# A change to a kernel

A Trainium2 kernel in raw Bass. Each change is traced through the code before it is run; then its result is given, and at the end why.

## The kernel

This version passes the check below. Parts that the changes do not touch are left out, as marked.

~~~python
from contextlib import ExitStack
import numpy as np
import concourse.bass as bass
import concourse.mybir as mybir
F32 = mybir.dt.float32
U32 = mybir.dt.uint32
ALU = mybir.AluOpType
ACT = mybir.ActivationFunctionType
AX = mybir.AxisListType.X
P = 128
BATCH, SEQ = 4, 1024
TOK = BATCH * SEQ
TILE = 512
TILES = TOK // TILE
# ... lines 15 to 18 left out
        self.at = {}
# ... lines 20 to 22 left out
class Engine:
# ... lines 24 to 32 left out
    def name_last(self, *label):
        key = (self.layer, *label)
        assert key not in self.found.at, key
        self.found.at[key] = (self.layer, self.name, tuple(self.loops), self.n)
    def did(self, label=None):
        self.n += 1
        if label is not None:
            self.name_last(*(label if isinstance(label, tuple) else (label,)))
        return self.sems[self.layer, self.name], 1
    def loaded(self, label=None):
        self.n += 15
        return self.did(label)[0], 16
    def last(self):
        return self._value(self.layer, self.name, tuple(self.loops), self.n, 0, None)
    def after(self, *label, back=0, of=None, layer=None):
        key = (layer or self.layer, *label)
        if self.known is None:
            return self.sems[layer or self.layer, self.name], 1
        return self._value(*self.known.at[key], back, of)
    def _value(self, layer, name, loops, n, back, of):
# ... lines 53 to 60 left out
        for loop in loops:
            per, turns = self.known.per[layer, name, loop]
# ... lines 63 to 67 left out
    def turns(self, loop, count, also=()):
        return _Turns(self, loop, count, also)
    def everything(self, layer):
        if self.known is None:
# ... lines 72 to 78 left out
        at = self.fori.__enter__()
# ... lines 80 to 87 left out
            e.n = base + per * self.count
            del e.loops[self.loop]
def tok(t):
    return slice(t * TILE, (t + 1) * TILE)
# ... lines 92 to 103 stand in the diff
QBLK, HID = 16, 352
LAYERS = ["cells", "coupling", "recurrence", "binary", "scan", "fp4", "rwkv", "entry", "local", "exit"]
def constants():
    c = {}
    i = np.arange(P)
    c["ident"] = np.eye(P)
    c["mean"] = np.full((P, P), 1.0 / P)
    c["block32"] = (i[:, None] // 32 == i[None] // 32) * 1.0
    c["negblock32"] = -c["block32"]
# ... lines 113 to 129 left out
    at, n = {}, 0
    for name, a in parts.items():
        at[name] = (n, a.shape[1], a.shape[0])
# ... lines 133 to 144 left out
def layouts(i):
# ... lines 146 to 170 left out
    w["binary"] = {"w": i["L1_ffn_weights"].T, "scale": col(i["L1_ffn_scale"]), "bias": col(i["L1_ffn_bias"])}
# ... lines 172 to 178 left out
class Ring:
# ... lines 180 to 182 left out
    def restart(self, phase="", per_turn=None):
        self.phase, self.per_turn, self.filled, self.drained = phase, per_turn, 0, 0
class Core:
    def __init__(self, nc, ctx, ins, out, places, known, found, layers):
        self.nc, self.ins, self.out, self.layers = nc, ins, out, layers
        self.sems = {(a, e): ctx.enter_context(nc.semaphore(f"{a}_{e}_done"))
                     for a in ["setup", *LAYERS] for e in ("tensor", "scalar", "vector", "pool", "sync")}
        self.sems.update({(a, e): ctx.enter_context(nc.semaphore(f"{a}_{e}_landed"))
                          for a in ("entry", "local", "exit") for e in STREAMS})
        self.sems["setup", "sync_steps"] = ctx.enter_context(nc.semaphore("sync_steps"))
# ... lines 193 to 199 stand in the diff
        self.w_at = {k: at for k, (at, _) in places.items()}
        self.dram = ins
        self.wbuf = [sb("weights_even", [P, max(self.wsize[k] for k in LAYERS[0:7:2])]),
                     sb("weights_odd", [P, max(self.wsize[k] for k in [*LAYERS[1:7:2], "ffn"])])]
        self.small = sb("small", [P, 2048])
        self.small2 = sb("small2", [P, 512])
        self.half = ctx.enter_context(nc.sbuf_tensor("constants_bf16", [P, P + 2 * 4 * 64], mybir.dt.bfloat16))
        self.heads = sb("heads", [P, 160])
        ps = ctx.enter_context(nc.psum_tensor("banks", [P, BANKS, TILE], F32))
        self.bank = [ps[:, n, :] for n in range(BANKS)]
        self.to_act = Ring("to_act", self.bank[0:4])
        self.to_dve = Ring("to_dve", self.bank[4:8])
        self.work = Work(self.bank[0:3])
    def c(self, name):
        at, n, rows = self.const_at[name]
        return self.const[0:rows, at:at + n]
    def w(self, layer, name, a=0, n=None):
        at, m, rows = self.w_at[layer][name]
        buf = self.wbuf[LAYERS.index(layer) % 2]
        return buf[0:rows, at + a:at + (m if n is None else a + n)]
    def fill(self, e, ring, implied=False):
        k, n = ring.filled, len(ring.banks)
        ring.filled += 1
# ... lines 223 to 235 left out
    def product(self, e, ring, pairs, rows=P, cols=TILE, implied=False):
        bank, label = self.fill(e, ring, implied)
        for n, (w, x) in enumerate(pairs):
            mm = self.nc.tensor.matmul(bank[0:rows, 0:cols], w, x, start=n == 0, stop=n == len(pairs) - 1)
        mm.then_inc(*e.did(label))
    def norm_pe(self, e, tag, src, sq, ready, centre=True, mean="mean"):
# ... lines 242 to 248 left out
    def norm_act(self, e, tag, src, sq, ready, eps, centre=True):
# ... lines 250 to 264 left out
    def norm_dve(self, e, tag, src, sq, dst, ready, scale=None, centre=True):
# ... lines 266 to 272 left out
        for t in range(TILES):
            e.eng.wait_ge(*e.after(tag, "rstd", t))
            if scale is None:
                self.nc.vector.tensor_tensor(dst[:, tok(t)], src[:, tok(t)], sq[:, tok(t)], ALU.mult).then_inc(
                    *e.did((tag, "x", t)))
            else:
                self.nc.vector.scalar_tensor_tensor(dst[:, tok(t)], src[:, tok(t)], scale, sq[:, tok(t)],
# ... lines 280 to 282 left out
    def begin(self, e, layer, bias=0):
        before = "setup" if layer == self.layers[0] else self.layers[self.layers.index(layer) - 1]
        for sem, n in e.everything(before):
# ... lines 286 to 289 left out
            e.eng.wait_ge(*e.after("weights"))
def add_product(core, e, t, dst, x):
    bank, label = core.drain(e, core.to_dve)
    core.nc.vector.tensor_tensor(dst[:, tok(t)], x[:, tok(t)], bank, ALU.add).then_inc(*e.did(label))
# ... lines 294 to 311 stand in the diff
def seqtile(t):
    return t // 2, slice((t % 2) * TILE, (t % 2 + 1) * TILE)
def cells_tensor(core, e):
# ... lines 315 to 319 left out
    for t in range(TILES):
        pe.wait_ge(*e.after("xp", t))
    def per_sequence(weight):
        for h in range(2):
            bank, label = core.fill(e, core.to_dve)
            for b in range(BATCH):
                mm = nc.tensor.matmul(bank[32 * b:32 * b + 32, :], weight,
                                      u["xp"][:, b * SEQ + h * TILE:b * SEQ + (h + 1) * TILE],
                                      start=True, stop=True)
            mm.then_inc(*e.did(label))
    for n in range(BLK):
        per_sequence(w("wk", 32 * n, 32))
    for n in range(BLK):
        per_sequence(w("router32", 32 * n, 32))
    per_sequence(w("wq"))
# ... lines 335 to 411 stand in the diff
        core.product(e, core.to_dve, [(w("router32"), u["xp"][:, tok(t)])])
    for t in range(TILES):
        pe.wait_ge(*e.after("oexp", t))
        core.product(e, core.to_dve, [(core.c("sumn"), u["ex"][:, tok(t)])])
    for t in range(TILES):
        pe.wait_ge(*e.after("gated", t))
        core.product(e, core.to_dve, [(w("wout"), u["sq"][:, tok(t)])])
    core.norm_pe(e, "ln", core.b[1], core.b[2], ("y",))
    e.leave()
def cells_scalar(core, e):
    nc, act, u = core.nc, e.eng, cells_buffers(core)
    G = STEPS // 4
    core.begin(e, "cells", bias=256)
    for t in range(TILES):
        bank, label = core.drain(e, core.to_act)
        nc.scalar.activation(u["xp"][:, tok(t)], bank, ACT.Silu).then_inc(*e.did(label))
        core.found.at[("cells", "xp", t)] = core.found.at[("cells", *label)]
    for t in range(TILES):
        b, time = t // 2, t
        act.wait_ge(*e.after("k", t))
        nc.scalar.activation(u["tmp"][:, tok(t)], u["kn"][:, tok(t)], ACT.Square).then_inc(*e.did(("ksq", t)))
    for t in range(TILES):
# ... lines 434 to 471 stand in the diff
    for t in range(TILES):
        act.wait_ge(*e.after("oshift", t))
        nc.scalar.activation(u["ex"][:, tok(t)], u["ex"][:, tok(t)], ACT.Exp).then_inc(*e.did(("oexp", t)))
    core.norm_act(e, "ln", core.b[1], core.b[2], ("y",), "eps5")
# ... lines 476 to 482 stand in the diff
    dve.wait_ge(*e.last())
    nc.vector.tensor_tensor(rest, bias, core.half[:, 0:TILE], ALU.subtract).then_inc(*e.did())
    dve.wait_ge(*e.last())
    nc.vector.tensor_copy(core.half[32:64, 0:TILE], rest[32:64]).then_inc(*e.did())
    nc.vector.tensor_copy(core.half[64:P, 0:TILE], rest[64:P]).then_inc(*e.did())
    dve.wait_ge(*e.last())
    nc.vector.tensor_tensor(rest[64:P], rest[64:P], core.half[64:P, 0:TILE], ALU.subtract).then_inc(*e.did())
    dve.wait_ge(*e.last())
    nc.vector.tensor_copy(core.half[64:P, 0:TILE], rest[64:P]).then_inc(*e.did())
    nc.vector.memset(core.half[:, TILE:TILE + P], 0.0).then_inc(*e.did())
# ... lines 493 to 499 stand in the diff
        core.found.at[("cells", "k", t)] = core.found.at[("cells", *label)]
    for t in range(TILES):
        bank, label = core.drain(e, core.to_dve)
        nc.vector.tensor_copy(u["lg"][:, tok(t)], bank).then_inc(*e.did(label))
    for h in range(2):
        bank, label = core.drain(e, core.to_dve)
        qd = u["qd"][:, 0:TOK].rearrange("p (t b) -> p t b", b=BATCH)[:, h * TILE:(h + 1) * TILE, :]
        tt(qd, bank.unsqueeze(2).broadcast_to([P, TILE, BATCH]),
           core.c("own_seq").unsqueeze(1).broadcast_to([P, TILE, BATCH]), ALU.mult).then_inc(*e.did(label))
    chain = lambda: dve.wait_ge(*e.last())
    lg = u["lg"][:, 0:TOK].rearrange("p (n t) -> p n t", n=BLK)
    ex = u["ex"][:, 0:TOK].rearrange("p (n t) -> p n t", n=BLK)
    wt = u["wt"][:, 0:TOK].rearrange("p (n t) -> p n t", n=BLK)
    row = [u["sq"][:, n * SEQ:(n + 1) * SEQ] for n in range(BLK)]
    chain()
    for n in range(BLK):
        first = True
        for m in [m for m in range(BLK) if m != n]:
            op = ALU.is_ge if m < n else ALU.is_gt
            tt(row[0] if first else row[1], lg[:, m, :], lg[:, n, :], op).then_inc(*e.did())
            chain()
            if not first:
                tt(row[0], row[0], row[1], ALU.add).then_inc(*e.did())
                chain()
            first = False
# ... lines 525 to 532 left out
    for t in range(TILES):
        dve.wait_ge(*e.after("knorm", t))
        nc.vector.tensor_scalar(u["tmp"][:, tok(t)], u["tmp"][:, tok(t)], 1e-6, None, ALU.add).then_inc(*e.did())
# ... lines 536 to 538 left out
        tt(u["kn"][:, tok(t)], u["kn"][:, tok(t)], u["tmp"][:, tok(t)], ALU.mult).then_inc(*e.did())
    dve.wait_ge(*e.after("lexp"))
    for a, b_, c_ in ((0, ex[:, 0, :], ex[:, 1, :]), (1, ex[:, 2, :], ex[:, 3, :])):
# ... lines 542 to 546 left out
    tt(wt, wt, ex, ALU.mult).then_inc(*e.did())
    chain()
    tt(wt, wt, row[0].unsqueeze(1).broadcast_to([P, BLK, SEQ]), ALU.mult).then_inc(*e.did())
    chain()
    tt(row[1], wt[:, 0, :], wt[:, 1, :], ALU.add).then_inc(*e.did())
    tt(row[2], wt[:, 2, :], wt[:, 3, :], ALU.add).then_inc(*e.did())
# ... lines 553 to 556 left out
    chain()
    tt(wt, wt, row[1].unsqueeze(1).broadcast_to([P, BLK, SEQ]), ALU.mult).then_inc(*e.did())
    chain()
# ... lines 560 to 668 stand in the diff
        for n in range(1, BLK):
            bank, label = core.drain(e, core.to_dve)
            chain()
            tt(u["lg"][:, tok(t)], u["lg"][:, tok(t)], bank, ALU.max).then_inc(*e.did(label))
        bank, label = core.drain(e, core.to_dve)
        chain()
        tt(u["ex"][:, tok(t)], bank, u["lg"][:, tok(t)], ALU.subtract).then_inc(*e.did(label))
        core.found.at[("cells", "oshift", t)] = core.found.at[("cells", *label)]
    for t in range(TILES):
        bank, label = core.drain(e, core.to_dve)
        nc.vector.reciprocal(u["lg"][:, tok(t)], bank).then_inc(*e.did(label))
    for t in range(TILES):
        sq = u["sq"][:, tok(t)]
        dve.wait_ge(*e.after("osig", t))
        tt(u["tmp"][:, tok(t)], u["tmp"][:, tok(t)], sq, ALU.mult).then_inc(*e.did())
        tt(u["lg"][:, tok(t)], u["lg"][:, tok(t)], sq, ALU.mult).then_inc(*e.did())
        chain()
        tt(u["tmp"][:, tok(t)], u["tmp"][:, tok(t)], u["lg"][:, tok(t)], ALU.mult).then_inc(*e.did())
        chain()
        tt(sq, u["tmp"][:, tok(t)], u["ex"][:, tok(t)], ALU.mult).then_inc(*e.did(("gated", t)))
# ... lines 689 to 692 left out
def cells_pool(core, e):
    nc, pool, u = core.nc, e.eng, cells_buffers(core)
    core.begin(e, "cells", bias=256)
    full = lambda a: a.rearrange("p (n i) -> p n i", n=BLK)
# ... lines 697 to 710 stand in the diff
            if s == HALF_STEPS:
# ... lines 712 to 725 stand in the diff
    pe, b, sm = e.eng, core.b, core.small
    w = lambda *a: core.w("coupling", *a)
    core.begin(e, "coupling")
# ... lines 729 to 756 left out
        bank, label = core.drain(e, core.to_act)
# ... lines 758 to 772 left out
def coupling_vector(core, e):
    nc, dve, b, sm = core.nc, e.eng, core.b, core.small
    w = lambda *a: core.w("coupling", *a)
    chain = lambda: dve.wait_ge(*e.last())
# ... lines 777 to 787 left out
    for c in range(CYCLES):
        src = b[5] if c else core.x
# ... lines 790 to 843 left out
        bank, label = core.drain(e, core.to_act)
# ... lines 845 to 849 left out
        bank, label = core.drain(e, core.to_act)
# ... lines 851 to 868 left out
    tt, ts, stt = nc.vector.tensor_tensor, nc.vector.tensor_scalar, nc.vector.scalar_tensor_tensor
    w = lambda *a: core.w("recurrence", *a)
    chain = lambda: dve.wait_ge(*e.last())
# ... lines 872 to 876 left out
        at = s * SEQ
# ... lines 878 to 897 left out
        bank, label = core.drain(e, core.to_dve)
# ... lines 899 to 942 left out
        bank, label = core.drain(e, core.to_dve)
# ... lines 944 to 947 left out
        bank, label = core.drain(e, core.to_dve)
# ... lines 949 to 979 left out
    chain = lambda: dve.wait_ge(*e.last())
# ... lines 981 to 985 left out
        bank, label = core.drain(e, core.to_dve)
# ... lines 987 to 1017 left out
        bank, label = core.drain(e, core.to_act)
        nc.scalar.activation(b[0][:, tok(t)], bank, ACT.Identity, bias=w("bin_e")).then_inc(*e.did(label))
        bank, label = core.drain(e, core.to_act)
# ... lines 1021 to 1023 left out
        bank, label = core.drain(e, core.to_act)
# ... lines 1025 to 1031 left out
    chain = lambda: dve.wait_ge(*e.last())
# ... lines 1033 to 1043 left out
        bank, label = core.drain(e, core.to_dve)
# ... lines 1045 to 1050 left out
SLOT = 2048
def round_fp4(core, e, tag, mag, sign, out, other, n, weights_of_sign=True):
    nc, sm = core.nc, core.small
    tt, ts, stt = nc.vector.tensor_tensor, nc.vector.tensor_scalar, nc.vector.scalar_tensor_tensor
    chain = lambda: e.eng.wait_ge(*e.last())
# ... lines 1056 to 1058 left out
    spread = lambda a: a.unsqueeze(2).broadcast_to([P, k, QBLK])
# ... lines 1060 to 1086 left out
def fp4_buffers(core):
    b = core.b
    half = lambda a, g: a[:, g % 2 * SLOT:g % 2 * SLOT + SLOT]
# ... lines 1090 to 1095 left out
WCOLS = [("gate", 0), ("up", 3 * P), ("down", 6 * P)]
WTOT = 6 * P + HID
def fp4_tensor(core, e):
    nc, pe, u = core.nc, e.eng, fp4_buffers(core)
    ident = core.c("ident")
    core.begin(e, "fp4")
    for t in range(TILES):
        bank, label = core.fill(e, core.to_act)
        for j in range(4):
            a = t * TILE + j * P
            mm = nc.tensor.transpose(bank[:, j * P:(j + 1) * P], core.x[:, a:a + P], ident)
        mm.then_inc(*e.did(label))
    pe.wait_ge(*e.after("wq"))
    for n in range(2):
        bank, label = core.fill(e, core.to_dve)
        for k, (a, m) in enumerate(KC):
            mm = nc.tensor.transpose(bank[:, a:a + m], u["wq"][0:m, WCOLS[n][1] + k * P:WCOLS[n][1] + (k + 1) * P],
                                     ident[0:m, 0:m])
        mm.then_inc(*e.did(label))
    bank, label = core.fill(e, core.to_dve)
    for k, (a, m) in enumerate(KC):
        mm = nc.tensor.transpose(bank[0:m, k * P:(k + 1) * P], u["wq"][:, 6 * P + a:6 * P + a + m], ident)
    mm.then_inc(*e.did(label))
    for g in range(4):
        pe.wait_ge(*e.after("xq", g))
        for t in (2 * g, 2 * g + 1):
            bank, label = core.fill(e, core.to_dve)
            for j in range(4):
                mm = nc.tensor.transpose(bank[:, j * P:(j + 1) * P],
# ... lines 1125 to 1133 left out
    for g in range(TILES):
# ... lines 1135 to 1137 left out
        for k, (a, m) in enumerate(KC):
            bank, label = core.fill(e, core.to_act)
            for j in range(4):
                mm = nc.tensor.transpose(bank[0:m, j * P:(j + 1) * P], u["q"](g)[:, j * HID + a:j * HID + a + m], ident)
# ... lines 1142 to 1150 left out
    for w, at, n in [("gate", 0, 3 * P), ("up", 3 * P, 3 * P), ("down", 6 * P, HID)]:
# ... lines 1152 to 1155 left out
        bank, label = core.drain(e, core.to_act)
# ... lines 1157 to 1188 left out
def fp4_vector(core, e):
# ... lines 1190 to 1193 left out
    for g in range(4):
        cut = slice(g * SEQ, (g + 1) * SEQ)
# ... lines 1196 to 1198 left out
        bank, label = core.drain(e, core.to_dve)
# ... lines 1200 to 1207 left out
        bank, label = core.drain(e, core.to_dve)
# ... lines 1209 to 1218 left out
        bank, label = core.drain(e, core.to_dve)
# ... lines 1220 to 1232 left out
RL, HS, WC = 2, 64, 16
# ... lines 1234 to 1252 left out
def rwkv_tensor(core, e):
    nc, pe, b, sm = core.nc, e.eng, core.b, core.small
    w = lambda r, name, *a: core.w("rwkv", f"{r}{name}", *a)
    ident = core.c("ident")
    core.begin(e, "rwkv")
    for r in range(RL):
# ... lines 1259 to 1275 left out
        for d in range(WC):
            for t in range(TILES):
                pe.wait_ge(*e.after(f"{r}pair", d, t))
                n = (TILE // WC) * (WC - d)
                src = b[7][:, tok(t)] if d == 0 else b[7][:, tok(t)].rearrange("p (c s) -> p c s", s=WC)[:, :, d:WC]
                core.product(e, core.to_dve, [(core.c("block64"), src)], cols=n)
        for s in range(BATCH):
# ... lines 1283 to 1293 left out
            S = b[6 + s % 2]
            for half in range(2):
                bank, label = core.fill(e, core.to_dve)
                for c in range(32 * half, 32 * half + 32):
# ... lines 1298 to 1301 left out
                    for h in range(2):
                        rows = slice(64 * h, 64 * h + 64)
                        mm = nc.tensor.matmul(bank[rows, (c % 32) * WC:(c % 32 + 1) * WC],
# ... lines 1305 to 1323 left out
def rwkv_scalar(core, e):
# ... lines 1325 to 1329 left out
    for r in range(RL):
# ... lines 1331 to 1368 left out
        for s in range(BATCH):
            for j in range(8):
# ... lines 1371 to 1379 left out
                for half in range(2):
                    bank, label = core.drain(e, core.to_act)
                    src = bank.rearrange("p (c v) -> p c v", v=P)
                    dst = b[6 + s % 2][:, (j * 8 + half * 4) * HS:(j * 8 + half * 4 + 4) * HS].rearrange(
# ... lines 1384 to 1400 left out
def rwkv_vector(core, e):
    nc, dve, b, sm = core.nc, e.eng, core.b, core.small
    tt, ts, stt = nc.vector.tensor_tensor, nc.vector.tensor_scalar, nc.vector.scalar_tensor_tensor
    w = lambda r, name, *a: core.w("rwkv", f"{r}{name}", *a)
    alias = lambda new, label: e.found.at.__setitem__(("rwkv", *new), e.found.at[("rwkv", *label)])
    chain = lambda: dve.wait_ge(*e.last())
# ... lines 1407 to 1418 left out
    for r in range(RL):
# ... lines 1420 to 1439 left out
        C, X, R, K, V, OUT, T = b[0], b[6], b[2], b[3], b[4], b[1], b[7]
# ... lines 1441 to 1578 left out
DEPTH, HEADS, HEAD, WIN = 6, 16, 64, 32
GROUPS = HEADS // 4
SUBS = TILE // P
HALVES = SEQ // TILE
QUARTERS, QTOK = 4, SEQ // 4
# ... lines 1584 to 1586 left out
MASKED = -1e25
# ... lines 1588 to 1592 left out
    half = np.arange(0, HEAD, 2, dtype=f)
# ... lines 1594 to 1604 left out
    first = np.where(seen & (k >= WIN), 0, MASKED)
    spread = (np.arange(P)[:, None] // 32 == np.arange(32)[None] // 8) * 1.0
# ... lines 1607 to 1619 left out
        for side, at in (("a", 0), ("gate", INNER)):
            w["b1" + side] = rows_of(col(g("b1")[at:at + INNER]))
        out["ffn"].append(w)
        half = lambda k, u: np.tile(col(g(k)[32 * u:32 * u + 32]), (4, 1))
# ... lines 1624 to 1631 left out
        self.banks, self.filled = banks, 0
# ... lines 1633 to 1647 left out
def local_buffers(core):
    b = core.b
    cut = lambda a, at, n: a[:, at:at + n]
    units = lambda a, n: a.rearrange("p (g u t) -> p g u t", u=2, t=n)
    even = core.wbuf[0]
    return dict(
        Z=b[8], Q=[units(cut(b[1], n * 2048, 2048), QTOK) for n in range(2)],
        K=[units(cut(a, 0, 2304), WIN + QTOK) for a in (b[2], b[0])],
# ... lines 1656 to 1663 left out
        sq=[cut(a, 3328, TILE) for a in (b[2], b[0])] + [cut(even, 3584 + n * TILE, TILE) for n in range(2)],
# ... lines 1665 to 1677 left out
def ffn_w(core, name, a=0, n=None):
    at, m, rows = core.w_at["ffn"][name]
# ... lines 1680 to 1690 left out
    st = core.streams(e)
# ... lines 1692 to 1738 left out
        src = scratch.rearrange("(g r) t -> r g t", r=4)[r].unsqueeze(0).broadcast_to([32, GROUPS, QTOK])
# ... lines 1740 to 1747 left out
    st = core.streams(e)
# ... lines 1749 to 1790 left out
    st = core.streams(e)
# ... lines 1792 to 1803 left out
class LocalTensor:
    def __init__(self, core, e):
        self.core, self.e, self.nc, self.pe, self.u = core, e, core.nc, e.eng, local_buffers(core)
        core.work.filled = 0
# ... lines 1808 to 1819 left out
        bank = self.core.work.fill(e, f, name, g)
# ... lines 1821 to 1826 left out
        bank = self.core.work.fill(e, f, name, "sums")
# ... lines 1828 to 1830 left out
                mm = self.nc.tensor.matmul(bank[32 * g:32 * g + 32, 0:QTOK], self.core.c("spread"),
                                           u["sq"][g][:, n * QTOK:(n + 1) * QTOK], start=n == 0, stop=n == 1,
                                           skip_group_check=True)
        mm.then_inc(*e.did(("filled", f, name, "sums")))
    def score_masks(self, f, jj):
        e, pe, u, nc, core = self.e, self.pe, self.u, self.nc, self.core
# ... lines 1837 to 1842 left out
        for bank in u["score_banks"]:
# ... lines 1844 to 1846 left out
    def score(self, f, jj, win):
        e, u = self.e, self.u
        place = [bank.rearrange("p (g w k) -> p g w k", g=2, k=2 * WIN) for bank in u["score_banks"]]
        Q, K = u["Q"][f % 2], u["K"][f % 2]
        at = jj * P + win * WIN
# ... lines 1852 to 1867 left out
        at = (2 * f + jj) * P + win * WIN
# ... lines 1869 to 1875 left out
        bank = u["value_banks"][win % 2]
# ... lines 1877 to 1893 left out
                    mm = self.nc.tensor.matmul(u["out_bank"][32 * win:32 * win + 32, jj * P:(jj + 1) * P],
                                               u["probT"][jj][:, 4 * g + win, n, :],
                                               u["slots"][(k + n - 1) % SLOTS][:, g * P:(g + 1) * P],
                                               start=(n, g) == (0 if k else 1, 0), stop=(n, g) == terms[-1],
                                               skip_group_check=True)
# ... lines 1899 to 1903 left out
            mm = self.nc.tensor.transpose(u["out_bank"][:, (2 + n) * P:(3 + n) * P], u["attention"][:, n * P:(n + 1) * P],
                                          self.core.c("ident"))
# ... lines 1906 to 1908 left out
        bank = self.core.work.fill(e, "mean", h)
# ... lines 1910 to 1917 left out
        bank = self.core.work.fill(e, "variance", h)
# ... lines 1919 to 1926 left out
        for side, at in (("gate", INNER + a), ("a", a)):
# ... lines 1928 to 1932 left out
        bank = self.core.work.fill(e, "down", h)
# ... lines 1934 to 1979 left out
    for name, at, m in (("ident", 0, P), ("mask", P, n), ("mask_first", P + n, n)):
# ... lines 1981 to 2067 left out
        self.core, self.e, self.nc, self.act, self.u = core, e, core.nc, e.eng, local_buffers(core)
# ... lines 2069 to 2173 left out
        self.core, self.e, self.nc, self.dve, self.u = core, e, core.nc, e.eng, local_buffers(core)
    def chain(self):
        self.dve.wait_ge(*self.e.last())
    def rope(self, f, name, g):
        e, dve, u, n = self.e, self.dve, self.u, NAMES.index(name)
        p, a, bank = 4 * n + g, (f + 1) % QUARTERS, self.core.work.place(e, f, name, g)
# ... lines 2180 to 2186 left out
        at = slice(a * QTOK, (a + 1) * QTOK)
# ... lines 2188 to 2209 left out
        for b, bank in enumerate(banks):
            self.nc.vector.tensor_reduce(top[:, 8 * b:8 * b + 8], bank, AX, ALU.max).then_inc(*e.did())
        self.chain()
        for b, bank in enumerate(banks):
# ... lines 2214 to 2511 left out
~~~

## The check

Each version is built for the chip and then run in the instruction-level simulator with its race detector on. The run must end, and the outputs must be finite and agree with the reference within bounds. A version can fail by a data race, a semaphore race, a deadlock, NaN or inf, wrong values, a read of memory that it has not written, or a refusal by the build. The simulator fills memory that was never written with NaN and refuses most reads of bytes that still belong to an earlier tile.

## Change 1, to the kernel above

~~~diff
--- before.py
+++ after.py
@@ -92,12 +92,9 @@
 def seq(b):
     return slice(b * SEQ, (b + 1) * SEQ)
 BLK, NST = 4, 32
-STEPS = 32
-PARTS = 1
+STEPS = 64
 HALF_STEPS = STEPS // 2
 CELL_TURNS = SEQ // STEPS
-NB = BLK // PARTS
-HALF = NB * NST
 FFN = 512
 CHUNK = 64
 SD = 8
@@ -193,7 +190,7 @@
         self.known, self.found = known, found
         sb = lambda name, shape: ctx.enter_context(nc.sbuf_tensor(name, shape, F32))
         self.x = sb("hidden", [P, TOK])
-        self.b = [sb(f"big{n}", [P, TOK + (BATCH * STEPS if n == 0 else 0)]) for n in range(9)]
+        self.b = [sb(f"big{n}", [P, TOK + int(n == 1)]) for n in range(9)]
         self.const_at, n = columns(constants())
         self.const = sb("constants_on_chip", [P, n])
         self.wsize = {k: n for k, (_, n) in places.items()}
@@ -294,18 +291,17 @@
     e.found.at[(e.layer, "y", t)] = e.found.at[(e.layer, *label)]
 def cells_buffers(core):
     b = core.b
-    st = core.b[7]
-    cut = lambda a, n: st[:, a:a + n]
+    cut = lambda a, n: b[7][:, a:a + n]
+    by_step = lambda a: cut(a, BLK * STEPS).rearrange("p (n s) -> p n s", n=BLK)
     return dict(
-        xp=b[0], kn=b[1], wt=b[2], knext=b[3], qd=b[4], lg=b[5], ex=b[6], tmp=b[7], sq=b[8],
-        xrep=b[5].rearrange("p (s c) -> p s c", c=P), beta=b[6].rearrange("p (s c) -> p s c", c=P),
-        kn_c=cut(0, 128).rearrange("p (n s) -> p n s", n=4), w_c=cut(128, 128).rearrange("p (n s) -> p n s", n=4),
-        om_c=cut(256, 128).rearrange("p (n s) -> p n s", n=4), qd_c=cut(384, 128),
-        S=[cut(512, 128), cut(640, 128)], aS=cut(768, 128), bS=cut(896, 128), kT=cut(1024, 128),
-        kS=[cut(1664, 128), cut(1792, 128)],
-        **{k: cut(at, 128).rearrange("p (n s) -> p n s", n=4) for k, at in (("kw_c", 1920), ("ko_c", 2048), ("knext_c", 2176))},
-        outer=cut(1152, 128), arg=cut(1280, 128), T=cut(1408, 128), wT=cut(1536, 128),
-        out_bank=[core.bank[4], core.bank[7]],
+        xp=b[0], kn=b[1], wt=b[2], v=b[3], qd=b[4], lg=b[5], ex=b[6], tmp=b[7], sq=b[8], beta=b[5],
+        own=b[6].rearrange("p (s c) -> p s c", c=P),
+        S=[cut(0, 128), cut(128, 128)], aS=cut(256, 128), bS=cut(384, 128), kT=cut(512, 128),
+        kS=[cut(640, 128), cut(768, 128)], qd_c=cut(896, BATCH * STEPS), vb=[cut(1152, 256), cut(1408, 256)],
+        kn_c=by_step(2048), w_c=by_step(2304), om_c=by_step(2560), knext_c=by_step(2816), kw_c=by_step(3072),
+        ko_c=by_step(3328),
+        step_bank=core.bank[0:2], outer=core.bank[2][:, 0:128], wT=core.bank[2][:, 128:256],
+        arg=core.bank[3][:, 0:128], T=core.bank[3][:, 128:256], out_bank=[core.bank[4], core.bank[7]],
     )
 def half_steps(h):
     return slice(h * HALF_STEPS, (h + 1) * HALF_STEPS)
@@ -335,77 +331,64 @@
     for t in range(TILES):
         pe.wait_ge(*e.after("ksq", t))
         core.product(e, core.to_act, [(core.c("block32"), u["tmp"][:, tok(t)])])
-    G = STEPS // 4
-    logit_bank = [core.bank[5], core.bank[6]]
-    def values(s, label):
-        for h in range(PARTS):
-            mm = nc.tensor.matmul(core.bank[s % 2 * 2 + h][:, 0:HALF], u["xrep"][:, s, :], w("wv", h * HALF, HALF),
-                                  start=True, stop=False, skip_group_check=True)
-        mm.then_inc(*e.did(label))
-    def logits(g, m):
-        bank = logit_bank[g % 2]
-        if m == 0:
-            nc.tensor.matmul(bank, core.half[:, TILE:TILE + P], core.half[:, 0:TILE], start=True, stop=False,
-                             skip_group_check=True)
-        return nc.tensor.matmul(bank[:, m * P:(m + 1) * P], u["xrep"][:, 4 * g + m, :], w("wbeta"),
-                                start=False, stop=m == 3, skip_group_check=True)
-    pe.wait_ge(*e.after("staged"))
-    pe.wait_ge(*e.after("lexp"))
-    for g in range(G):
-        pe.wait_ge(*e.after("xrep0", g))
+    for k in range(core.to_act.filled - 4, core.to_act.filled):
+        pe.wait_ge(*e.after("drained", "to_act", core.to_act.phase, k))
+    def all_tokens(bank, weight, g, start):
+        for m in range(4):
+            for b in range(BATCH):
+                at = b * SEQ + (4 * g + m) * HALF_STEPS
+                mm = nc.tensor.matmul(bank[32 * b:32 * b + 32, m * P:(m + 1) * P], u["xp"][:, at:at + HALF_STEPS], weight,
+                                      start=start, stop=True, skip_group_check=True)
+        return mm
+    for g in range(TILES):
         if g >= 2:
-            pe.wait_ge(*e.after("beta0", g - 2))
-        for m in range(4):
-            mm = logits(g, m)
-        mm.then_inc(*e.did(("logits0", g)))
-    pe.wait_ge(*e.after("beta0", G - 1))
-    pe.wait_ge(*e.after("coefficients"))
-    values(0, ("v0",))
+            pe.wait_ge(*e.after("v_kept", g - 2))
+        all_tokens(core.bank[g % 2], w("wv"), g, True).then_inc(*e.did(("v_all", g)))
+    for g in range(TILES):
+        if g >= 2:
+            pe.wait_ge(*e.after("beta_kept", g - 2))
+        bank = core.bank[2 + g % 2]
+        nc.tensor.matmul(bank, core.half[:, TILE:TILE + P], core.half[:, 0:TILE], start=True, stop=False,
+                         skip_group_check=True)
+        all_tokens(bank, w("wbeta"), g, False).then_inc(*e.did(("beta_all", g)))
+    def value_and_beta(s, label):
+        nc.tensor.matmul(u["step_bank"][s % 2][:, 0:2 * P], u["own"][:, s % HALF_STEPS, :], u["vb"][s // HALF_STEPS], start=True, stop=False, skip_group_check=True).then_inc(*e.did(label))
     def read_out(s, label):
         bank, c = u["out_bank"][s // HALF_STEPS], s % HALF_STEPS * BATCH
         nc.tensor.matmul(bank[:, c:c + BATCH], u["S"][(s + 1) % 2], u["qd_c"][:, s * BATCH:(s + 1) * BATCH],
                          start=True, stop=True, skip_group_check=True).then_inc(*e.did(label))
-    with e.turns("time", SEQ // STEPS):
+    pe.wait_ge(*e.after("vb_first"))
+    pe.wait_ge(*e.after("own"))
+    pe.wait_ge(*e.after("coefficients"))
+    value_and_beta(0, "v_first")
+    with e.turns("time", CELL_TURNS):
         for s in range(STEPS):
-            at = lambda x, h: x[:, h * HALF:(h + 1) * HALF]
-            pe.wait_ge(*(e.after("kS", s - 1) if s else e.after("kS", STEPS - 1, back=1)))
-            for h in range(PARTS):
-                nc.tensor.matmul(core.bank[s % 2 * 2 + h][:, 0:HALF], core.c("negblock32"),
-                                 at(u["kS"][(s - 1) % 2], h), start=False, stop=False, skip_group_check=True)
-            for h in range(PARTS):
-                pe.wait_ge(*(e.after("kT", s - 1, h) if s else e.after("kT", STEPS - 1, h, back=1)))
-                nc.tensor.matmul(core.bank[s % 2 * 2 + h][:, 0:HALF], core.c("negblock32"),
-                                 at(u["kT"], h), start=False, stop=True,
-                                 skip_group_check=True).then_inc(*e.did(("delta", s, h)))
-            if s > 0:
-                pe.wait_ge(*e.after("S", s - 1, PARTS - 1))
-            else:
-                pe.wait_ge(*e.after("S", STEPS - 1, PARTS - 1, back=1))
+            before, back = (s - 1) % STEPS, {} if s else {"back": 1}
+            bank = u["step_bank"][s % 2][:, 0:P]
+            pe.wait_ge(*e.after("kS", before, **back))
+            pe.wait_ge(*e.after("bS", s, **back))
+            nc.tensor.matmul(bank, core.c("negblock32"), u["kS"][before % 2], start=False, stop=False, skip_group_check=True)
+            pe.wait_ge(*e.after("kT", before, **back))
+            nc.tensor.matmul(bank, core.c("negblock32"), u["kT"], start=False, stop=True,
+                             skip_group_check=True).then_inc(*e.did(("delta", s)))
+            pe.wait_ge(*e.after("S", before, **back))
             if s == 1:
                 pe.wait_ge(*e.after("qd_c", 0, back=1))
                 pe.wait_ge(*e.after("out", 0, back=1))
             if s == HALF_STEPS + 1:
                 pe.wait_ge(*e.after("qd_c", 1))
                 pe.wait_ge(*e.after("out", 1))
-            read_out((s - 1) % STEPS, ("Sq", (s - 1) % STEPS))
-            if s >= 1:
-                pe.wait_ge(*e.after("outer", s - 1, PARTS - 1))
-            else:
-                pe.wait_ge(*e.after("outer", STEPS - 1, PARTS - 1, back=1))
-            if (s + 1) % 4 == 0:
-                pe.wait_ge(*(e.after("xrep", (s + 1) // 4, back=1) if s + 1 < STEPS else e.after("xrep", 0)))
-            values((s + 1) % STEPS, ("v", (s + 1) % STEPS))
-            g, m = (s // 4 - 1) % G, s % 4
-            if m == 0:
-                pe.wait_ge(*e.after("xrep", g, back=int(s < 4)))
-                pe.wait_ge(*e.after("beta", (g - 2) % G, back=int(s < 8)))
-            mm = logits(g, m)
-            if m == 3:
-                mm.then_inc(*e.did(("logits", g)))
-    pe.wait_ge(*e.after("S", STEPS - 1, PARTS - 1))
+            read_out(before, ("Sq", before))
+            pe.wait_ge(*e.after("outer", before, **back))
+            if s + 1 == HALF_STEPS:
+                pe.wait_ge(*e.after("vb", 1))
+            if s + 1 == STEPS:
+                pe.wait_ge(*e.after("vb", 0))
+            value_and_beta((s + 1) % STEPS, ("v", (s + 1) % STEPS))
+    pe.wait_ge(*e.after("S", STEPS - 1))
     read_out(STEPS - 1, "Sq_last")
-    for label in [("beta", G - 1), ("out_last",)]:
-        pe.wait_ge(*e.after(*label))
+    pe.wait_ge(*e.after("bS", 0))
+    pe.wait_ge(*e.after("out_last"))
     for t in range(TILES):
         for n in range(BLK):
             core.product(e, core.to_dve, [(w("router128", P * n, P), u["xp"][:, tok(t)])])
@@ -434,38 +417,63 @@
         bank, label = core.drain(e, core.to_act)
         nc.scalar.activation(u["tmp"][:, tok(t)], bank, ACT.Sqrt).then_inc(*e.did(label))
         core.found.at[("cells", "knorm", t)] = core.found.at[("cells", *label)]
+    for g in range(TILES):
+        act.wait_ge(*e.after("v_all", g))
+        nc.scalar.activation(u["v"][:, tok(g)], core.bank[g % 2], ACT.Copy).then_inc(*e.did(("v_kept", g)))
     act.wait_ge(*e.after("lmax"))
     nc.scalar.activation(u["ex"][:, 0:TOK], u["lg"][:, 0:TOK], ACT.Exp).then_inc(*e.did("lexp"))
+    for g in range(TILES):
+        act.wait_ge(*e.after("beta_all", g))
+        if g == 0:
+            act.wait_ge(*e.after("lexp"))
+        nc.scalar.activation(u["beta"][:, tok(g)], core.bank[2 + g % 2], ACT.Sigmoid).then_inc(*e.did(("beta_kept", g)))
     act.wait_ge(*e.after("staged"))
-    def repeat_x(g, start, label, turn=None):
-        src = u["xp"][:, start:start + TOK].rearrange("p (b t) -> p t b", b=BATCH)
-        src = src[:, 0:4, :] if turn is None else src[:, bass.ds(turn * STEPS, 4), :]
-        nc.scalar.activation(u["xrep"][:, 4 * g:4 * g + 4, :].rearrange("p s (b j) -> p s b j", b=BATCH),
-                             src.unsqueeze(3).broadcast_to([P, 4, BATCH, 32]), ACT.Copy).then_inc(*e.did(label))
-    for g in range(G):
-        repeat_x(g, 4 * g, ("xrep0", g))
-    for g in range(G):
-        act.wait_ge(*e.after("logits0", g))
-        nc.scalar.activation(u["beta"][:, 4 * g:4 * g + 4, :].rearrange("p s c -> p (s c)"),
-                             core.bank[5 + g % 2], ACT.Sigmoid).then_inc(*e.did(("beta0", g)))
+    def copy(dst, src, label=None):
+        nc.scalar.activation(dst, src, ACT.Copy).then_inc(*e.did(label))
+    def copy_steps(dst, name, h, start, label):
+        last = {"knext_c": 1}.get(dst, 0)
+        src = u[name][:, last:TOK + last].rearrange("p (n t) -> p n t", n=BLK)
+        copy(u[dst][:, :, half_steps(h)], src[:, :, bass.ds(start, HALF_STEPS)], label)
+    def copy_tile(name, h, start, label):
+        at = {"v": 0, "beta": P}[name]
+        copy(u["vb"][h][:, at:at + P], u[name][:, bass.ds(start, P)], label)
+    def keep_out(h, at, label):
+        out = u["sq"][:, 0:TOK].rearrange("p (b t) -> p b t", b=BATCH)[:, :, at]
+        copy(out, u["out_bank"][h][:, 0:HALF_STEPS * BATCH].rearrange("p (t b) -> p b t", b=BATCH), label)
+    ident = core.c("ident").rearrange("p (b s) -> p s b", b=BATCH).unsqueeze(3).broadcast_to([P, HALF_STEPS, BATCH, 32])
+    copy(u["own"].rearrange("p s (b j) -> p s b j", b=BATCH), ident, "own")
+    act.wait_ge(*e.after("beta_kept", TILES - 1))
+    copy(u["vb"][0][:, 0:P], u["v"][:, 0:P])
+    copy(u["vb"][0][:, P:2 * P], u["beta"][:, 0:P], "vb_first")
+    act.wait_ge(*e.after("coefficients"))
     nc.scalar.preload_act_table(ACT.Sigmoid)
-    with e.turns("time", SEQ // STEPS) as turn:
+    with e.turns("time", CELL_TURNS) as turn:
+        after, earlier_turn = ((turn + 1) % CELL_TURNS) * STEPS, ((turn + CELL_TURNS - 1) % CELL_TURNS) * STEPS
         for s in range(STEPS):
-            for h in range(PARTS):
-                act.wait_ge(*e.after("arg", s, h))
-                if s % 4 == 3 and h == PARTS - 1:
-                    act.wait_ge(*(e.after("v", s)))
-                nc.scalar.activation(u["T"][:, h * HALF:(h + 1) * HALF], u["arg"][:, h * HALF:(h + 1) * HALF],
-                                     ACT.Tanh).then_inc(*e.did(("T", s, h)))
-            if s % 4 == 3:
-                g = s // 4
-                repeat_x(g, STEPS + 4 * g, ("xrep", g), turn)
-            if s % 4 == 0:
-                g = (s // 4 - 2) % G
-                act.wait_ge(*e.after("bS", 4 * g + 3, back=int(s < 8)))
-                act.wait_ge(*e.after("logits", g, back=int(s < 4)))
-                nc.scalar.activation(u["beta"][:, 4 * g:4 * g + 4, :].rearrange("p s c -> p (s c)"),
-                                     core.bank[5 + g % 2], ACT.Sigmoid).then_inc(*e.did(("beta", g)))
+            act.wait_ge(*e.after("arg", s))
+            nc.scalar.activation(u["T"], u["arg"], ACT.Tanh).then_inc(*e.did(("T", s)))
+            h = 0 if s >= HALF_STEPS else 1
+            start = after if h == 0 else turn * STEPS + HALF_STEPS
+            chore = s % HALF_STEPS
+            if chore == 2:
+                copy_steps("w_c", "wt", h, start, ("w_c", h))
+            if chore == 3:
+                copy_steps("knext_c", "kn", h, start, ("knext_c", h))
+            if chore == 4:
+                copy_steps("kn_c", "kn", h, start, ("kn_c", h))
+            if chore == 5:
+                act.wait_ge(*e.after("Sq", HALF_STEPS - 1 if h == 0 else STEPS - 1))
+                copy(u["qd_c"][:, h * P:(h + 1) * P], u["qd"][:, bass.ds(start * BATCH, P)], ("qd_c", h))
+            if chore == 6:
+                done = turn * STEPS if h == 0 else earlier_turn + HALF_STEPS
+                keep_out(h, bass.ds(done, HALF_STEPS), ("out", h))
+            if chore == 7:
+                act.wait_ge(*e.after("v", HALF_STEPS - 1 if h == 0 else STEPS - 1, **({"back": 1} if h else {})))
+                copy_tile("v", h, start * BATCH, None)
+            if chore == 8:
+                copy_tile("beta", h, start * BATCH, ("vb", h))
+    act.wait_ge(*e.after("Sq_last"))
+    keep_out(1, slice(SEQ - HALF_STEPS, SEQ), "out_last")
     act.wait_ge(*e.after("out_last"))
     for t in range(TILES):
         nc.scalar.activation(u["tmp"][:, tok(t)], u["sq"][:, tok(t)], ACT.Sigmoid).then_inc(*e.did(("osig", t)))
@@ -476,7 +484,7 @@
     e.leave()
 def cells_vector(core, e):
     nc, dve, u = core.nc, e.eng, cells_buffers(core)
-    tt, G = nc.vector.tensor_tensor, STEPS // 4
+    tt = nc.vector.tensor_tensor
     core.begin(e, "cells", bias=512)
     bias, rest = core.w("cells", "bbeta"), core.small[:, 0:TILE]
     nc.vector.tensor_copy(core.half[:, 0:TILE], bias).then_inc(*e.did())
@@ -493,7 +501,6 @@
     dve.wait_ge(*e.last())
     for row in (0, 32, 64):
         nc.vector.memset(core.half[row:row + 1, TILE:TILE + P], 1.0).then_inc(*e.did())
-    nc.vector.memset(u["xp"][:, TOK:], 0.0).then_inc(*e.did("xp_pad"))
     for t in range(TILES):
         bank, label = core.drain(e, core.to_dve)
         nc.vector.tensor_copy(u["kn"][:, tok(t)], bank).then_inc(*e.did(label))
@@ -560,109 +567,60 @@
     nc.vector.memset(u["tmp"][:, 0:2048], 0.0).then_inc(*e.did("staged"))
     chain()
     kn = u["kn"][:, 0:TOK].rearrange("p (n t) -> p n t", n=BLK)
-    knext = u["knext"].rearrange("p (n t) -> p n t", n=BLK)
-    nc.vector.tensor_copy(knext[:, :, 0:SEQ - 1], kn[:, :, 1:SEQ]).then_inc(*e.did())
-    nc.vector.memset(knext[:, :, SEQ - 1:SEQ], 0.0).then_inc(*e.did("knext"))
+    nc.vector.memset(u["kn"][:, TOK:], 0.0).then_inc(*e.did())
     for bank in u["out_bank"]:
         nc.vector.memset(bank[:, 0:HALF_STEPS * BATCH], 0.0).then_inc(*e.did())
     chain()
-    def copy_key(h, at):
-        nc.vector.tensor_copy(u["kn_c"][:, :, half_steps(h)], kn[:, :, at]).then_inc(*e.did())
-    def copy_weight(h, at):
-        nc.vector.tensor_copy(u["w_c"][:, :, half_steps(h)], wt[:, :, at]).then_inc(*e.did())
     def rest_of_weight(h, label):
-        chain()
         nc.vector.tensor_scalar(u["om_c"][:, :, half_steps(h)], u["w_c"][:, :, half_steps(h)], -1.0, 1.0, ALU.mult,
                                 ALU.add).then_inc(*e.did(label))
-    def copy_next_key(h, at, label):
-        nc.vector.tensor_copy(u["knext_c"][:, :, half_steps(h)], knext[:, :, at]).then_inc(*e.did(label))
     def weigh_next_key(h):
-        chain()
         tt(u["kw_c"][:, :, half_steps(h)], u["knext_c"][:, :, half_steps(h)], u["w_c"][:, :, half_steps(h)],
            ALU.mult).then_inc(*e.did())
-    def copy_query(h, start, label):
-        n = HALF_STEPS * BATCH
-        nc.vector.tensor_scalar(u["qd_c"][:, h * n:(h + 1) * n], u["qd"][:, bass.ds(start, n)], 1.0, None,
-                                ALU.mult).then_inc(*e.did(label))
-    def keep_out(h, at, label):
-        out = u["sq"][:, 0:TOK].rearrange("p (b t) -> p b t", b=BATCH)[:, :, at]
-        bank = u["out_bank"][h][:, 0:HALF_STEPS * BATCH]
-        nc.vector.tensor_scalar(out, bank.rearrange("p (t b) -> p b t", b=BATCH), 1.0, None, ALU.mult).then_inc(
-            *e.did(label))
-    copy_key(0, half_steps(0))
-    copy_weight(0, half_steps(0))
+    nc.vector.tensor_copy(u["kn_c"][:, :, half_steps(0)], kn[:, :, half_steps(0)]).then_inc(*e.did())
+    nc.vector.tensor_copy(u["w_c"][:, :, half_steps(0)], wt[:, :, half_steps(0)]).then_inc(*e.did())
+    nc.vector.tensor_copy(u["knext_c"][:, :, half_steps(0)], kn[:, :, 1:HALF_STEPS + 1]).then_inc(*e.did())
+    nc.vector.tensor_copy(u["qd_c"][:, 0:P], u["qd"][:, 0:P]).then_inc(*e.did())
+    chain()
     rest_of_weight(0, None)
-    copy_next_key(0, half_steps(0), "keys_first")
     weigh_next_key(0)
-    copy_query(0, 0, "coefficients")
-    dve.wait_ge(*e.after("beta0", G - 1))
-    chain()
-    def spread(v, s, h):
-        return v[:, NB * h:NB * h + NB, s].unsqueeze(2).broadcast_to([P, NB, NST])
-    cut = lambda a, h: a[:, h * HALF:(h + 1) * HALF].rearrange("p (n i) -> p n i", n=NB)
-    with e.turns("time", CELL_TURNS) as turn:
-        after, back_one = ((turn + 1) % CELL_TURNS) * STEPS, ((turn + CELL_TURNS - 1) % CELL_TURNS) * STEPS
-        first, second = bass.ds(after, HALF_STEPS), bass.ds(turn * STEPS + HALF_STEPS, HALF_STEPS)
+    e.name_last("coefficients")
+    chain()
+    def spread(v, s):
+        return v[:, :, s].unsqueeze(2).broadcast_to([P, BLK, NST])
+    cut = lambda a: a.rearrange("p (n i) -> p n i", n=BLK)
+    with e.turns("time", CELL_TURNS):
         for s in range(STEPS):
-            S, new = u["S"][s % 2], u["S"][(s + 1) % 2]
-            for h in range(PARTS):
-                dve.wait_ge(*e.after("delta", s, h))
-                bank = core.bank[s % 2 * 2 + h][:, 0:HALF].rearrange("p (n i) -> p n i", n=NB)
-                tt(cut(u["outer"], h), bank, spread(u["kn_c"], s, h), ALU.mult).then_inc(*e.did(("outer", s, h)))
-            for h in range(PARTS):
-                dve.wait_ge(*e.after("outer", s, h))
-                tt(cut(u["arg"], h), cut(u["outer"], h), cut(u["bS"], h), ALU.add).then_inc(*e.did(("arg", s, h)))
-            if s == 1:
-                copy_key(1, second)
-            if s == 2:
-                copy_weight(1, second)
-            if s == 3:
-                rest_of_weight(1, ("om_c", 1))
-            if s == 4:
-                copy_next_key(1, second, ("knext_c", 1))
-            if s == 5:
-                weigh_next_key(1)
-            if s == 6:
-                dve.wait_ge(*e.after("Sq", STEPS - 1))
-                copy_query(1, turn * (STEPS * BATCH) + HALF_STEPS * BATCH, ("qd_c", 1))
-            if s == 7:
-                keep_out(1, bass.ds(back_one + HALF_STEPS, HALF_STEPS), ("out", 1))
-            if s == HALF_STEPS + 1:
-                copy_key(0, first)
-            if s == HALF_STEPS + 2:
-                copy_weight(0, first)
-            if s == HALF_STEPS + 3:
-                rest_of_weight(0, ("om_c", 0))
-            if s == HALF_STEPS + 4:
-                copy_next_key(0, first, ("knext_c", 0))
-            if s == HALF_STEPS + 5:
-                weigh_next_key(0)
-            if s == HALF_STEPS + 6:
-                dve.wait_ge(*e.after("Sq", HALF_STEPS - 1))
-                copy_query(0, after * BATCH, ("qd_c", 0))
-            if s == HALF_STEPS + 7:
-                keep_out(0, bass.ds(turn * STEPS, HALF_STEPS), ("out", 0))
-            for h in range(PARTS):
-                dve.wait_ge(*e.after("T", s, h))
-                tt(cut(u["kT"], h), cut(u["T"], h), spread(u["kw_c"], s, h), ALU.mult).then_inc(*e.did(("kT", s, h)))
-                tt(cut(u["wT"], h), cut(u["T"], h), spread(u["w_c"], s, h), ALU.mult).then_inc(*e.did(("wT", s, h)))
-            for h in range(PARTS):
-                dve.wait_ge(*e.after("aS", s))
-                if s > 1:
-                    dve.wait_ge(*e.after("Sq", s - 2))
-                else:
-                    dve.wait_ge(*e.after("Sq", STEPS - 2 + s, back=1 - s))
-                dve.wait_ge(*e.after("wT", s, h))
-                tt(cut(new, h), cut(u["wT"], h), cut(u["aS"], h), ALU.add).then_inc(*e.did(("S", s, h)))
-            ahead = (s + 1) % STEPS
-            if ahead % 4 == 0:
-                dve.wait_ge(*e.after("beta", ahead // 4, back=int(0 < ahead // 4 < G - 2)))
-            dve.wait_ge(*e.after("S", s, PARTS - 1))
-            tt(u["bS"], new, u["beta"][:, ahead, :], ALU.mult).then_inc(*e.did(("bS", ahead)))
-    dve.wait_ge(*e.after("Sq_last"))
-    keep_out(1, slice(SEQ - HALF_STEPS, SEQ), "out_last")
-    chain()
-    dve.wait_ge(*e.after("xrep", STEPS // 4 - 1))
+            new, ahead = u["S"][(s + 1) % 2], (s + 1) % STEPS
+            if s == 0:
+                dve.wait_ge(*e.after("kn_c", 0, back=1))
+            if s == HALF_STEPS:
+                dve.wait_ge(*e.after("kn_c", 1))
+            dve.wait_ge(*e.after("delta", s))
+            tt(cut(u["outer"]), cut(u["step_bank"][s % 2][:, 0:P]), spread(u["kn_c"], s), ALU.mult).then_inc(
+                *e.did(("outer", s)))
+            dve.wait_ge(*e.after("outer", s))
+            tt(u["arg"], u["outer"], u["bS"], ALU.add).then_inc(*e.did(("arg", s)))
+            half, chore = 0 if s >= HALF_STEPS else 1, s % HALF_STEPS
+            if chore == 4:
+                dve.wait_ge(*e.after("w_c", half))
+                rest_of_weight(half, ("om_c", half))
+            if chore == 5:
+                dve.wait_ge(*e.after("knext_c", half))
+                weigh_next_key(half)
+            dve.wait_ge(*e.after("T", s))
+            tt(cut(u["kT"]), cut(u["T"]), spread(u["kw_c"], s), ALU.mult).then_inc(*e.did(("kT", s)))
+            tt(cut(u["wT"]), cut(u["T"]), spread(u["w_c"], s), ALU.mult).then_inc(*e.did(("wT", s)))
+            dve.wait_ge(*e.after("aS", s))
+            if s > 1:
+                dve.wait_ge(*e.after("Sq", s - 2))
+            else:
+                dve.wait_ge(*e.after("Sq", STEPS - 2 + s, back=1 - s))
+            dve.wait_ge(*e.after("wT", s))
+            tt(new, u["wT"], u["aS"], ALU.add).then_inc(*e.did(("S", s)))
+            dve.wait_ge(*e.after("v", ahead))
+            dve.wait_ge(*e.after("S", s))
+            tt(u["bS"], new, u["step_bank"][ahead % 2][:, P:2 * P], ALU.mult).then_inc(*e.did(("bS", ahead)))
     for t in range(TILES):
         bank, label = core.drain(e, core.to_dve)
         nc.vector.tensor_copy(u["lg"][:, tok(t)], bank).then_inc(*e.did(label))
@@ -697,14 +655,13 @@
     def rest_of_next_key(h, label):
         nc.gpsimd.tensor_tensor(u["ko_c"][:, :, half_steps(h)], u["knext_c"][:, :, half_steps(h)],
                                 u["om_c"][:, :, half_steps(h)], ALU.mult).then_inc(*e.did(label))
-    pool.wait_ge(*e.after("keys_first"))
+    pool.wait_ge(*e.after("coefficients"))
     rest_of_next_key(0, "ko_first")
     pool.wait_ge(*e.last())
     with e.turns("time", CELL_TURNS):
         for s in range(STEPS):
             S = u["S"][s % 2]
-            for h in range(PARTS):
-                pool.wait_ge(*(e.after("S", s - 1, h) if s else e.after("S", STEPS - 1, h, back=1)))
+            pool.wait_ge(*(e.after("S", s - 1) if s else e.after("S", STEPS - 1, back=1)))
             by = lambda v: v[:, :, s].unsqueeze(2).broadcast_to([P, BLK, NST])
             if s == 0:
                 pool.wait_ge(*e.after("ko_c", 0, back=1))
@@ -712,14 +669,11 @@
                 pool.wait_ge(*e.after("ko_c", 1))
             nc.gpsimd.tensor_tensor(full(u["kS"][s % 2]), full(S), by(u["ko_c"]), ALU.mult).then_inc(*e.did(("kS", s)))
             nc.gpsimd.tensor_tensor(full(u["aS"]), full(S), by(u["om_c"]), ALU.mult).then_inc(*e.did(("aS", s)))
-            if s == 6:
-                pool.wait_ge(*e.after("om_c", 1))
-                pool.wait_ge(*e.after("knext_c", 1))
-                rest_of_next_key(1, ("ko_c", 1))
-            if s == HALF_STEPS + 6:
-                pool.wait_ge(*e.after("om_c", 0))
-                pool.wait_ge(*e.after("knext_c", 0))
-                rest_of_next_key(0, ("ko_c", 0))
+            half, chore = 0 if s >= HALF_STEPS else 1, s % HALF_STEPS
+            if chore == 6:
+                pool.wait_ge(*e.after("om_c", half))
+                pool.wait_ge(*e.after("knext_c", half))
+                rest_of_next_key(half, ("ko_c", half))
     e.leave()
 CYCLES, BASE = 3, 0.1
 def coupling_tensor(core, e):
~~~

### Trace

1. The diff, hunk by hunk.
 - Constants: STEPS 32 to 64, so HALF_STEPS 32 and CELL_TURNS 16; PARTS, NB, HALF go.
 - Buffers: b[0] loses its pad of 128 columns; b[1] gains one column.
 - `cells_buffers`: v=b[3], beta=b[5], own=b[6], scratch in b[7]; step_bank = banks 0, 1; outer, wT in bank 2; arg, T in bank 3; out banks 4 and 7.
 - Tensor: v and beta for all tokens go out before the loop; each step selects through `own`.
 - Scalar: evacuates v and beta, builds `own`, and does the copies inside the loop.
 - Vector: copies move to scalar; bS reads PSUM.
 - Pool: waits lose the part index; ko_c at chores 6.

2. Sizes in b[7]. vb ends at 1408+256=1664; kn_c starts at 2048; six blocks of BLK*STEPS=256 end at 3584, under 4096. qd_c 896+256=1152, which meets vb. `memset(u["tmp"][:, 0:2048])` covers S, kS, kT, qd_c, vb. `own` is TOK=4096 = 32 steps x 128. core.half columns are 128+512=640, and TILE+P=640. Fits.

3. Layout of v. `all_tokens` writes, for group g, m, batch b: rows 32b..32b+31, columns m*128; row 32b+j holds token (4g+m)*32+j. So v column block B=4g+m holds 32 time steps. Blocks number 8*4=32 = SEQ/32. `own[:, s, :]` is lhsT: own[p, s, (b,j)] = ident[p, (b s)] as p s b, that is 1 where p = 32b+s. Output row (b,j) = sum over p of own*vb[p] = vb[32b+s]. Right for step s of the block. `copy_tile` start is start*BATCH: block index start/32 times 128 = start*4. Right.

4. Broadcast legality: `rearrange("p (b s) -> p s b").unsqueeze(3).broadcast_to([P,32,4,32])` gives p plus three dims; the destination has the same. The old `repeat_x` had the same number of dims. Operand steps lie within the row, as the Trainium skill asks.

5. Does `beta_kept` overwrite lg too early? beta is b[5]=lg; `lexp` reads lg and beta's first waits lexp. But does the vector still read lg after lexp? The lg comparisons (`row` ranking) precede lmax in vector order, or lie in lines 525 to 532. Lines 525 to 532 are left out, and lmax is presumably last there; the old kernel wrote xrep into b[5] only after `staged`. The vector after lexp works on ex, wt, row; lines 542-546 and 553-556 are left out. Printed lines show no lg read after lexp. `own` in b[6]=ex waits on `staged`, after wt*ex. Closed by `act.wait_ge(*e.after("staged"))`.

6. v=b[3]: scalar writes it before staged. In the old code b[3] was knext, written after staged. Does anything before use b[3]? The dictionary gives b[3] no other name. Fresh for cells; begin waits for everything in the layer before.

7. Bank use before the loop. to_act uses banks 0..3. The v fill writes banks 0, 1 after waiting drains for the last four to_act fills, hence all four banks. Fill labels are in left-out lines, though the "drained" key is formed by the same ring phase. Does the drain's label equal ("drained", ring, phase, k)? The passing code's `core.found.at[("cells", *label)]` takes a label tuple; the form is unseen, so no finding rests on it.

8. Beta banks 2, 3: first written after the drains too. g>=2 waits beta_kept g-2. `start=True` bias matmul clears the bank, then logits accumulate with start=False over rows 32b, on set bits. The bias matmul covers all 512 columns and 128 rows. But does the pe wait "staged" for core.half? core.half is written by vector at its start, before lmax. PE's earlier wait is ksq, which follows "k" from vector's copies; those come after the halves in vector order. The last memsets of core.half rows have no wait between them and k copies, yet the semaphore is one count per engine (`sems[layer, name]`), and after("k", t) waits for the count including those increments. Each increment comes at completion; a count of n needs all earlier n-1. Closed by `act.wait_ge(*e.after("k", t))` and `pe.wait_ge(*e.after("ksq", t))`.

9. v accumulations with start=True, four m and four b per bank: each start clears the bits of its quadrant in the bank, data kept; nothing accumulates later. Row tile: xp is K=128, column tile 32. Fine.

10. Loop entry. Banks 0, 1: `value_and_beta(0)` writes bank 0 after `vb_first`, which scalar raises after beta_kept and v_kept, so reads of banks 0 to 3 are done. Vector first writes bank 2 (outer) after delta 0, later than vb_first. Arg reads bS initial: bS at b[7] was memset 0, S=0, kT=0, kS[1]=0. Right: initial state is zero, and delta = v - 0.

11. Step bank accumulation: value matmul start=True over 256 columns sets bits there; two negblock32 add to columns 0:128; columns 128:256 hold beta. While beta is read by vector for bS(ahead), PE must not write that bank: `pe.wait_ge(*e.after("bS", s, **back))` comes before the first delta. For s=0 back=1: bS label ("bS",0) is made at s=63 of the previous turn; the first turn with back=1 must fall to a value from before the loop. That is at count base + per*(turn-1)+offset, at most base for turn 0, hence met. bS for s=5 is made in vector step 4 in the same turn. Right, no back.

12. PSUM bank conflicts in the loop. Write of v(s+1) into bank (s+1)%2 while vector reads bank s%2 (outer s)? v(s+1) is issued in PE iteration s after `after("outer", before)`, before = s-1 in bank (s+1)%2. Done. bS(s) read bank s%2. Bank (s+1)%2's last reads: outer(s-1), bS(s-1), both earlier in vector. Good. Vector's bS reads bank ahead%2 after `after("v", ahead)`; PE next writes that bank at delta(ahead), which waits bS. Closed.
 `("v", 0)` at s=63 is waited in same turn: pe names ("v",0) in iteration 63. Good. First turn's v_first lies before the loop.

13. Banks 2, 3: outer, wT in bank 2, arg, T in bank 3. Vector writes outer, reads outer, writes arg to bank 3; ACT reads arg, writes T in bank 3, both ACT; vector reads T after T(s). Vector's next arg(s+1) write: after kT, wT reads, same engine; ACT done. Between T start and the vector wait, vector's chores touch SBUF only. tensor_tensor inputs from PSUM: `tt(u["arg"], u["outer"], u["bS"])` has one PSUM, bS in SBUF. `tt(new, wT, aS)`: one PSUM. kT: T PSUM, kw_c SBUF. bS: new SBUF, bank PSUM. All keep the limit of one PSUM input that the Trainium skill's PSUM page sets, and all writes are fp32.

14. Out banks 4, 7: memset by vector after k, logits, q drains. PE's Sq writes wait S. Did the to_dve ring leave fills pending? All drained by qd. First turn s=0 `read_out(63)` writes bank 7, columns 124..127, after `after("S",63, back=1)`, using S[0] and qd_c column 252, zeroed. Fine; but is the memset of bank 7 ordered? `coefficients` follows. keep_out(1) at chore 6 in first turn (s=6) reads bank 7 memset data plus that column: finite, writes earlier_turn = 15*64+32 columns; overwritten by out_last. sq is free by then (rows used earlier; staged passed). Good.

15. keep_out read against Sq writes in the same bank. ACT at s=6, h=1 reads bank 7: PE writes bank 4 in iterations 1..32 (before=0..31). Bank 7 written at s=0 (Sq 63) and s=33 on. ACT at chore 5 waits Sq 63: `after("Sq", STEPS-1)` is made at PE s=0 of this turn. Good. PE at s=33 waits ("qd_c",1),("out",1). ACT at s=38, h=0 reads bank 4; waits Sq 31 (PE s=32). PE next writes bank 4 at s=1 next turn, waits out 0 back=1. Closed.

16. qd_c halves: h=1 copied at s=5 after Sq 63; used from PE iteration 33. h=0 copied at s=37 after Sq 31; used next turn at s=1. For `start*BATCH`, after wraps on the last turn. Fine. The first half is vector's, 0:P.

17. vb hazards. vb[1] written at ACT s=7, 8 (h=1) after wait `("v", 63, back=1)`: v(63) last turn reads vb[1]. Right. PE reads vb[1] at s+1=32 after ("vb",1). vb[0] at s=39, 40 after v 31 (made at PE s=30). PE reads it at s=63 after ("vb",0). Good.

18. kn_c h=1 at ACT s=4 (`chore == 4`); last vector reader is outer(63) of last turn; ACT waited arg 4. Vector read from s=32 after wait kn_c 1. kn_c 0 written at s=36 after arg 36; last reader outer(31). Fine. w_c h=1 written at s=2: readers wT(63), weigh; arg 2 is after. om_c from w_c at vector s=4 waits w_c; reader of om_c half 1 in pool: aS(63), done before S(63), waited through `after("aS", s)`. knext_c half 1 at ACT s=3: readers are vector weigh at s=37's other half; half 1's own at s=5 last turn; pool ko_c half 1 at s=6 last turn, read knext_c; ordered by pool aS(7) and vector waits. kw_c half 1 written at s=5, last read kT(63), same engine and completed through delta's chain. It reads w_c half 1, awaited at s=4. Pool ko_c half at s=6 after om_c; last reader kS(63), covered by vector's wait on aS(63) before S(63), which pool awaits at s=0. Cross-core partitions are the same.

19. Semantic check: weigh uses knext*w; the first vector copy of `kn[:, :, 1:33]`; knext of block 31 is kn column 1024 = next n's first token, or the zero pad at TOK. ACT copy from `u["kn"][:, 1:TOK+1]` in steps of SEQ: last token's knext is wrong for n<3 but feeds only kS/kT after the final step, into delta of a step never run. S itself does not use knext. But is it finite? Yes, and column TOK is memset. The skipped case is harmless; b[0] pad gone is no longer read.

20. Deadlock look: ACT at s=5 waits Sq 63, PE s=0. ACT at s=37 waits Sq 31, PE s=32, needing S(31). ACT s=7 waits old. ACT s=39 waits v 31. PE s=33 waits qd_c 1 from ACT s=5 and out 1 from ACT s=6. PE s=63 waits vb 0 from ACT s=40. Pool s=32 waits ko_c 1. No cycle. Vector s=4 waits w_c issued at ACT s=2. Scalar chores wait no later step.

21. Vector after the loop: first fill of to_dve banks 4 to 7 follows `out_last`. PE waits bS 0, outer, out_last, so bank 4, 7 reads are done. The vector writes lg (b[5]=beta): last beta copy is ACT s=40, before out_last. Closed; ex (own) is written after PE's products, behind the last value_and_beta. osig reads sq after `act.wait_ge(*e.after("out_last"))`. tmp scratch overwritten by Sigmoid at osig after out_last: kn_c, S, bS live? Vector's last bS, S[0] and bS write are in b[7]; scalar waits Sq_last (S 63), not bS. osig t=0 writes b[7] columns 0:512, holding S[0], which the final bS reads, and bS at 384:512, which it writes. What orders it? Sq_last comes after S 63 only; out_last follows Sq_last on ACT. Vector's bS(0) waits only S(63) and v 0. Old code raised out_last from the vector, after the last bS, and osig waited on that. Now `e.after("bS", 0)` is awaited by PE only, not by scalar.

22. Is it closed elsewhere? The turns exit (lines 80 to 87) is left out; a loop end may barrier engines, but the printed part shows only counters. ACT: T(63), then Sq_last, keep_out copy, wait out_last, then Sigmoid into tmp[:, 0:512]. The lines between 21's waits give no path from bS(0) to ACT: PE's Sq_last is issued before PE waits bS. So the ACT write is unordered with vector's S[0] read and bS write. Pool's final work is fine: vector waits aS(63) before S(63), and Sq_last comes after S 63.

23. Weighing. Every in-loop hand-over closes, the reuse of the step banks by `after("bS", s)` and `after("outer", before)`. The post-loop Sigmoid over b[7] lacks the wait that the moved `keep_out` used to give, unless the unseen loop exit orders the engines. The forecast is a race, tempered by that unseen exit.

Verdict before the run: it fails with a data race (chance of passing: 42 in 100).

### Result

The version failed with a data race.

~~~text
RaceCondition: Single-core race (core 0)
WRITE(big7) without proper synchronization with prior op READ(big7) which is DVE instruction #6309, but this WRITE is only synchronized with DVE instructions through #6308.
Prior Instruction I-16160 : DVE TensorTensor wait:S[cells_vector_done]>=R[DVE_tmp_16157] out=[dt.float32@big7_set+384:[[4096, 128], [1, 128]]] in=[dt.float32@big7_set:[[4096, 128], [1, 128]], dt.float32@banks_set+128:[[4096, 128], [1, 128]]] op=AluOpType.mult  update:S[cells_vector_done]++1
Current Instruction I-10339 : ACT Activation wait:S[cells_scalar_done]>=1549 out=[dt.float32@big7_set:[[4096, 128], [1, 512]]] in=[dt.float32@big8_set:[[4096, 128], [1, 512]], 0, 1, 0] func=ActivationFunctionType.Sigmoid  update:S[cells_scalar_done]++1
~~~

## Trying a fix

Steps 21 and 22 found it. DVE #6309 is the last `bS` product: it reads `S[0]` at big7+0 and beta at banks+128, and writes big7+384. The ACT Sigmoid writes big7 columns 0 to 511, synchronized only through DVE #6308. `cells_scalar` must wait for `("bS", 0)` before that loop.

~~~diff
--- before.py
+++ after.py
@@ -476,4 +476,5 @@
     keep_out(1, slice(SEQ - HALF_STEPS, SEQ), "out_last")
     act.wait_ge(*e.after("out_last"))
+    act.wait_ge(*e.after("bS", 0))
     for t in range(TILES):
         nc.scalar.activation(u["tmp"][:, tok(t)], u["sq"][:, tok(t)], ACT.Sigmoid).then_inc(*e.did(("osig", t)))
~~~

The new wait counts the last `bS` write, which also completes its read of `S[0]`, so every `osig` write to b[7] follows the loop's last vector use. That product needs only `v` 0 and `S` 63, neither of which waits for ACT's tail, so no cycle arises. The tensor function already uses the same label after its loop. The remaining risk is a second fault in the tail or wrong values that the race hid. Chance of passing: 88 in 100.

The patched version passed the check.

The run confirms that one ScalarE wait removes the reported race and that no other fault showed behind it; the patched version was not run on a chip. It cures the fault and gives up only the unsafe overlap of the first Sigmoid with the last `bS` product. The wait could also stand before the final `keep_out`, so that `out_last` itself would cover that product.

## Why change 1 failed

A write that overlaps bytes an earlier operation reads or writes must be ordered after it. The message shows that rule for a prior read. Before the change VectorE raised `out_last` after its last `bS` multiply, so ScalarE's wait on that label covered it.

The Trainium skill's architecture page says that engines run in parallel and synchronize only through semaphores, so a chip has the hazard. The last bS feeds no further step, so a spoiled read would be harmless, but a late bS write would corrupt gates that are multiplied later.

The trace in hindsight. The forecast was right, and by the reported cause. Steps 21 and 22 decided it.

Step 21 has one slip, "PE waits bS 0, outer, out_last": after the loop it waits for S 63, bS 0 and out_last, while the last outer wait in the loop is for step 62. The conclusion about banks 4 and 7 stands, because ScalarE raises `out_last` with its final copy out of bank 7, after all its copies out of bank 4.

The message settles the doubt in step 23: the loop exit does not order this pair. Steps 5, 7, 11 and 22 rested partly on left-out lines; step 5's "presumably" is a guess. The patched version's pass shows no fault at those places.

To carry over. When a labelled operation moves to another engine, list what its old engine had finished before raising that label, and check that every waiter on it still covers that work, especially scratch that is reused right after a loop.
